# A change to a kernel

A Trainium2 kernel in Tile for eight cores. Each change is traced through the code before it is run; then its result is given, and at the end why.

## The inputs

From the reference program:

~~~python
kernel_name = 'mk_conv_attn_hybrid_d2_conv_nchw256_r4_ddac19'
~~~

The reference program's inputs, by name, type and shape, before any split over the cores:

~~~text
x: bfloat16 [4, 64, 56, 56]
L0_conv_w1c: bfloat16 [32, 64]
L0_conv_b1c: bfloat16 [32]
L0_conv_w2c: bfloat16 [32, 64]
L0_conv_b2c: bfloat16 [32]
L0_conv_w3c: bfloat16 [64, 64]
L0_conv_b3c: bfloat16 [64]
L0_conv_bn1_g: bfloat16 [32]
L0_conv_bn1_b: bfloat16 [32]
L0_conv_bn1_m: bfloat16 [32]
L0_conv_bn1_v: bfloat16 [32]
L0_conv_cw1: bfloat16 [32, 32]
L0_conv_bn2_g: bfloat16 [32]
L0_conv_bn2_b: bfloat16 [32]
L0_conv_bn2_m: bfloat16 [32]
L0_conv_bn2_v: bfloat16 [32]
L0_conv_cw2: bfloat16 [8, 32]
L0_conv_cw2_b: bfloat16 [8]
L1_attn_att_w: bfloat16 [192]
L1_attn_z_w: bfloat16 [64, 128]
L1_attn_z_b: bfloat16 [64]
L1_attn_r_w: bfloat16 [64, 128]
L1_attn_r_b: bfloat16 [64]
L1_attn_f_w: bfloat16 [64, 128]
L1_attn_f_b: bfloat16 [64]
L1_ffn_Wg: bfloat16 [64, 8]
L1_ffn_bg: bfloat16 [8]
L1_ffn_W1: bfloat16 [8, 64, 256]
L1_ffn_b1: bfloat16 [8, 256]
L1_ffn_W2: bfloat16 [8, 256, 64]
L1_ffn_b2: bfloat16 [8, 64]
~~~

## The kernel

This version passes the check below. Parts that the changes do not touch are left out, as marked.

~~~python
import contextlib
import numpy as np
import concourse.bass as bass
from concourse import mybir
AF = mybir.ActivationFunctionType
ALU = mybir.AluOpType
AX = mybir.AxisListType
BF = mybir.dt.bfloat16
HF = mybir.dt.float16
F32 = mybir.dt.float32
NODE = 128
SAFE_LIMIT = 75.0 ** 2 / 128
def input_shard_spec():
    return {"x": (("core_a", "core_b"), None, None, None)}
def _tables():
    p = np.arange(128)
    g, q = p // 32, p % 32
    eye = np.eye(128)
    t = {}
    t["ident"] = eye
    t["pair"] = ((p[:, None] % 64) // 2 == (p[None, :] % 64) // 2).astype(float) / 4
    same = (g[:, None] == g[None, :]).astype(float) / 64
# ... lines 23 to 34 left out
    half = (p[:, None] // 64 == p[None, :] // 64).astype(float) / 64
    t["C2"] = eye - half
    t["C2h"] = (eye - half) * 0.5
    t["J64"] = half
    t["identh"] = eye * 0.5
    t["negbc"] = -((p[:, None] < 64) & (r[:, None] == r[None, :])).astype(float)
# ... lines 41 to 54 left out
def win(t, off, dims):
    a = t[:]
    return bass.AP(tensor=a.tensor, offset=a.offset + off, ap=[list(a.ap[0])] + [list(d) for d in dims])
def dram(t, off, dims):
    a = t[:]
    return bass.AP(tensor=a.tensor, offset=a.offset + off, ap=[list(d) for d in dims])
def _pair_sends(tc, cc, sem, src, dst):
    from concourse.libnrt import PhysicalAddress, get_dma_mask_from_physical, logical_to_physical_core_id
    from concourse.kernels.custom_comms.operand import DstId, remote_transfer
    inc = None
    for arm in tc.SwitchCoreId([mybir.EngineType.Pool], n=NODE):
# ... lines 66 to 74 left out
        cc.remote_dma_fused([remote_transfer(
            dst_ids=[DstId(rid=pa.rid, pnc=pa.pnc)], dma_engine_mask=mask, remote_sem=sem.sem, src=src, dst=dst)])
    return inc
def _slow_attention(tc, PA, xall, xta, pr2, C, slow):
    nc = tc.nc
    V, A, T = nc.vector, nc.scalar, nc.tensor
    mm = T.matmul
    with tc.sbuf_pool(name="slw", bufs=1) as SL:
        qs = SL.tile([64, 1568], HF, name="qs")
        V.tensor_scalar(qs[:], xta[0:64, 0, :], pr2[0:64, 1:2], pr2[0:64, 0:1], op0=ALU.mult, op1=ALU.add)
        res = SL.tile([64, 1568], HF, name="res")
        sc = SL.tile([98, 8, 392], F32, name="sc_f")
        pr = SL.tile([98, 3136], HF, name="pr_f")
        vv = SL.tile([98, 4, 65], HF, name="vv_f")
        V.memset(vv[:, :, 64:65], 1.0)
        with tc.For_i(0, 1568, 98) as q0:
            qc = SL.tile([64, 98], HF, name="qc")
            V.tensor_copy(qc[:], qs[:, bass.ds(q0, 98)])
            for k in range(4):
                ps = PA.tile([98, 3, 512], F32, name="ps_s", tag="sc0")
# ... lines 95 to 97 left out
            nm = SL.tile([98, 1], F32, name="nm")
# ... lines 99 to 101 left out
            acc = SL.tile([98, 65], F32, name="acc_f")
            V.memset(acc[:], 0.0)
            with tc.For_i(0, 3136, 392) as k0:
                kc = SL.tile([64, 392], HF, name="kc")
                V.tensor_copy(kc[:], xall[0:64, bass.ds(k0, 392)])
                pc = SL.tile([98, 392], HF, name="pc_f")
                V.tensor_copy(pc[:], pr[:, bass.ds(k0, 392)])
                pt = PA.tile([98, 4, 256], HF, name="pt_s", tag="sc0")
                for c in range(4):
                    T.transpose(pt[:, c, 0:64], kc[:, 98 * c:98 * c + 98], C("ident", slice(0, 64), 64))
                    T.transpose(pt[:, c, 64:162], pc[:, 98 * c:98 * c + 98], C("ident", slice(0, 98), 98))
                V.tensor_copy(vv[:, :, 0:64], pt[:, :, 0:64])
                pT = SL.tile([98, 4, 98], HF, name="pT")
                V.tensor_copy(pT[:], pt[:, :, 64:162])
                po = PA.tile([98, 65], F32, name="po_s", tag="sc0")
                for c in range(4):
                    mm(po[:], pT[:, c, :], vv[:, c, :], start=c == 0, stop=c == 3)
                V.tensor_tensor(acc[:], acc[:], po[:], op=ALU.add)
            rd = SL.tile([98, 1], F32, name="rd_s")
            V.reciprocal(rd[:], acc[:, 64:65])
            at = SL.tile([98, 64], HF, name="at_s")
            V.tensor_scalar(at[:], acc[:, 0:64], rd[:], None, op0=ALU.mult)
            pa = PA.tile([64, 98], HF, name="pa_s", tag="sc0")
            T.transpose(pa[:], at[:], C("ident", slice(0, 98), 98))
            V.tensor_copy(res[:, bass.ds(q0, 98)], pa[:])
        for h in range(2):
            V.tensor_copy(slow[64 * h:64 * h + 64, :], res[:, 784 * h:784 * h + 784])
def kernel(tc, ins, outs):
    nc = tc.nc
    V, A, T, G, S = nc.vector, nc.scalar, nc.tensor, nc.gpsimd, nc.sync
    act = A.activation
    mm = T.matmul
    tt = V.tensor_tensor
# ... lines 135 to 140 left out
    with st:
        P = st.enter_context(tc.sbuf_pool(name="sb", bufs=1))
        xs = P.tile([128, 34, 56], BF, name="xs")
        xi = x[0]
        ct = P.tile([128, arr.shape[1]], HF, name="ct")
        prow = P.tile([10, 32], BF, name="prow")
        wn = P.tile([128, 64], BF, name="wn")
        mkt = P.tile([128, 1], F32, name="mkt")
        c1 = P.tile([128, 32], BF, name="c1")
        c2 = P.tile([32, 32], BF, name="c2")
        S.dma_start(out=xs[0:64, 3:17, :], in_=xi[:, 0:14, :])
        A.dma_start(out=xs[64:128, 0:17, :], in_=xi[:, 25:42, :])
        G.dma_start(out=ct[:, 0:512], in_=tab[:, 0:512])
        S.dma_start(out=xs[0:64, 17:34, :], in_=xi[:, 14:31, :])
        A.dma_start(out=xs[64:128, 17:31, :], in_=xi[:, 42:56, :])
        for i, n in enumerate(("w1c", "w2c")):
            G.dma_start(out=wn[32 * i:32 * i + 32, :], in_=ins["L0_conv_" + n][:, :])
        G.dma_start(out=wn[64:128, :], in_=ins["L0_conv_w3c"][:, :])
        S.dma_start(out=mkt[:], in_=tmk[bass.ds(pid, 1), :].rearrange("o p -> p o"))
        pn = ["bn1_g", "bn1_v", "bn2_g", "bn2_v", "bn1_b", "bn1_m", "bn2_b", "bn2_m", "b1c", "b2c"]
        for i, n in enumerate(pn):
            (S, S, S, S, S, A, A, A, G, G)[i].dma_start(out=prow[i:i + 1, :], in_=dram(ins["L0_conv_" + n], 0, [[32, 1], [1, 32]]))
        A.preload_act_table_set("natural_log_exp_and_others")
        S.dma_start(out=xs[0:64, 0:3, :], in_=xi[:, 3:0:-1, :])
        A.dma_start(out=xs[64:128, 31:34, :], in_=xi[:, 54:51:-1, :])
        A.dma_start(out=c1[:], in_=dram(ins["L0_conv_cw1"], 0, [[0, 4], [32, 32], [1, 32]]))
        G.dma_start(out=c2[:], in_=dram(ins["L0_conv_cw2"], 0, [[32, 8], [0, 4], [1, 32]]))
        S.dma_start(out=ct[:, 512:], in_=tab[:, 512:])
        def C(n, rows=slice(0, 128), w=128, o=0):
            return ct[rows, off[n] + o:off[n] + o + w]
        eps = P.tile([128, 1], F32, name="eps")
        V.memset(eps[:], 1e-5)
        t1 = P.tile([128, 2, 392], HF, name="t1")
        xta = P.tile([128, 2, 1568], HF, name="xta")
        pr2 = P.tile([128, 8], F32, name="pr2")
        conv = contextlib.ExitStack()
        CP = conv.enter_context(tc.sbuf_pool(name="conv", bufs=1))
        u = CP.tile([128, 392], HF, name="u")
        vp = CP.tile([128, 13, 62], HF, name="vp")
        vs = CP.tile([128, 13, 62], HF, name="vs")
        x3p = CP.tile([128, 2, 13, 62], HF, name="x3p")
        x4 = CP.tile([128, 2, 34, 62], HF, name="x4")
        xres = CP.tile([128, 2, 392], HF, name="xres")
        y2 = CP.tile([128, 49, 392], HF, name="y2")
        w1bd = CP.tile([128, 128], HF, name="w1bd")
        w2bd = CP.tile([128, 32], HF, name="w2bd")
        bias2 = CP.tile([128, 1], F32, name="bias2")
        bb = CP.tile([128, 4], F32, name="bb")
        wt4 = CP.tile([128, 4, 4, 32], HF, name="wt4")
        sx = CP.tile([128, 64], HF, name="sx")
        xf = xs[:].rearrange("p a b -> p (a b)")
        b3row = CP.tile([1, 64], BF, name="b3row")
        S.dma_start(out=b3row[:], in_=dram(ins["L0_conv_b3c"], 0, [[64, 1], [1, 64]]))
        with tc.psum_pool(name="pp", bufs=1, reuse_waits="tile") as PP:
            pairt = CP.tile([128, 128], F32, name="pairt")
            V.tensor_copy(pairt[:], C("pair"))
            br4 = CP.tile([1, 2, 4, 8, 4], BF, name="br4")
            b3v = b3row[:].rearrange("p (h s q) -> p s h q", s=2, q=4)
            for s in range(2):
                G.tensor_copy(br4[:, s], b3v[:, s].unsqueeze(1).to_broadcast([1, 4, 8, 4]))
            wns = CP.tile([128, 2, 64], HF, name="wns")
            V.tensor_copy(wns[:], wn[:].unsqueeze(1).to_broadcast([128, 2, 64]))
            pw = PP.tile([128, 128], HF, name="pw", tag="pm")
            T.transpose(pw[:], wns[:].rearrange("p a b -> p (a b)"), C("ident"))
            wt = CP.tile([128, 128], HF, name="wt")
            V.tensor_scalar(wt[:], pw[:], mkt[:], None, op0=ALU.mult)
            st6 = CP.tile([128, 4, 6], F32, name="st6")
# ... lines 208 to 210 left out
            mv = CP.tile([128, 2], F32, name="mv")
            V.bn_aggr(mv[:], st6[:])
            m2 = CP.tile([128, 1], F32, name="m2")
            tt(m2[:], mv[:, 0:1], mv[:, 0:1], op=ALU.mult)
            tt(mv[:, 1:2], mv[:, 1:2], m2[:], op=ALU.add)
            pg = PP.tile([128, 2], F32, name="pg")
            mm(pg[:], pairt[:], mv[:], start=True, stop=True)
            gm = CP.tile([128, 2], F32, name="gm")
# ... lines 219 to 223 left out
            pr4 = CP.tile([10, 4, 32], BF, name="pr4")
            V.tensor_copy(pr4[:], prow[:].unsqueeze(1).to_broadcast([10, 4, 32]))
            ppr = PP.tile([128, 10], F32, name="ppr", tag="t0")
            mm(ppr[:], pr4[:].rearrange("p a b -> p (a b)"), C("ident", slice(0, 10), 10), start=True, stop=True)
            pr = CP.tile([128, 10], F32, name="pr")
            V.tensor_copy(pr[:], ppr[:])
            inv = CP.tile([128, 2], F32, name="inv")
# ... lines 231 to 233 left out
            tmp = CP.tile([128, 2], F32, name="tmp")
# ... lines 235 to 237 left out
            mean16 = CP.tile([128, 1], HF, name="mean16")
            V.tensor_copy(mean16[:], gm[:, 0:1])
            mean_n = CP.tile([128, 1], HF, name="mean_n")
            V.tensor_scalar(mean_n[:], gm[:, 0:1], -1.0, None, op0=ALU.mult)
            V.tensor_scalar(wt4[:, 0:2], wt[:, 0:64].rearrange("p (k o) -> p k o", k=2).unsqueeze(2).to_broadcast([128, 2, 4, 32]),
                            m2[:], None, op0=ALU.mult)
            for s in range(2):
                V.tensor_scalar(wt4[:, 2 + s].rearrange("p k (h q) -> p k h q", q=4),
                                wt[:, 64:128].rearrange("p (h s q) -> p s h q", s=2, q=4)[:, s].unsqueeze(1).to_broadcast([128, 4, 8, 4]),
                                m2[:], None, op0=ALU.mult)
            pb = PP.tile([128, 4], F32, name="pb", tag="pg")
            for k in range(2):
                mm(pb[:, k:k + 1], wt4[:, k].rearrange("p a b -> p (a b)"), mean16[:], start=True, stop=True, skip_group_check=True)
            tt(bb[:, 0:2], pr[:, 8:10], pb[:, 0:2], op=ALU.subtract)
            V.tensor_scalar(bb[:, 0:2], bb[:, 0:2], inv[:, 0:1], None, op0=ALU.mult)
            tt(bb[:, 0:1], bb[:, 0:1], tmp[:, 0:1], op=ALU.add)
            pu = PP.tile([128, 512], F32, name="pu")
            pv = PP.tile([128, 2, 512], F32, name="pv")
# ... lines 256 to 264 left out
            V.tensor_scalar(vp[:, 0:9, 3:59], pv[:, 0, 0:504].rearrange("p (a b) -> p a b", b=56), inv[:, 0:1], bb[:, 1:2],
                            op0=ALU.mult, op1=ALU.add)
            act(vp[:, 9:13, 3:59], pv[:, 1, 0:224].rearrange("p (a b) -> p a b", b=56), AF.Identity, bias=bb[:, 1:2], scale=inv[:, 0:1])
            vpf, vsf = vp[:].rearrange("p a b -> p (a b)"), vs[:].rearrange("p a b -> p (a b)")
            def pads(r):
                V.tensor_copy(vp[:, r, 0:3], vp[:, r, 6:3:-1])
                V.tensor_copy(vp[:, r, 59:62], vp[:, r, 57:54:-1])
            pads(slice(0, 9))
            V.tensor_copy(vsf[:, 0:557], vpf[:, 1:558])
            pads(slice(9, 13))
            V.tensor_copy(vsf[:, 557:805], vpf[:, 558:806])
            cb = CP.tile([128, 4, 32], HF, name="cb")
            V.scalar_tensor_tensor(cb[:], c1[:].unsqueeze(1).to_broadcast([128, 4, 32]), inv[:, 1:2],
                                   C("bm").rearrange("p (a b) -> p a b", a=4), op0=ALU.mult, op1=ALU.mult)
            pw2_ = PP.tile([128, 128], HF, name="pw2_", tag="t0")
            T.transpose(pw2_[:], cb[:].rearrange("p a b -> p (a b)"), C("ident"))
            act(w1bd[:], pw2_[:], AF.Copy)
            cb2 = CP.tile([32, 4, 32], HF, name="cb2")
            G.tensor_tensor(cb2[:], c2[:].unsqueeze(1).to_broadcast([32, 4, 32]),
                            C("bm2", slice(0, 32)).rearrange("p (a b) -> p a b", a=4), op=ALU.mult)
            pw2 = PP.tile([128, 32], HF, name="pw2", tag="pm")
            T.transpose(pw2[:], cb2[:].rearrange("p a b -> p (a b)"), C("ident", slice(0, 32), 32))
            act(w2bd[:], pw2[:], AF.Copy)
            G.tensor_scalar(sx[:], C("SX", w=64), mkt[:], None, op0=ALU.mult)
            pb2 = PP.tile([128, 2], F32, name="pb2", tag="t0")
            for s in range(2):
                mm(pb2[:, s:s + 1], wt4[:, 2 + s].rearrange("p a b -> p (a b)"), mean_n[:], start=True, stop=False, skip_group_check=True)
                mm(pb2[:, s:s + 1], br4[:, s].rearrange("p a b c -> p (a b c)"), C("ident", slice(0, 1), 1), start=False, stop=True, skip_group_check=True)
            act(bb[:, 2:4], pb2[:], AF.Copy)
        brow = P.tile([5, 64], BF, name="brow")
# ... lines 295 to 297 left out
        arow = P.tile([1, 128], BF, name="arow")
        S.dma_start(out=arow[:], in_=dram(ins["L1_attn_att_w"], 64, [[64, 1], [1, 128]]))
        wg = P.tile([64, 3, 2, 128], BF, name="wg")
        for i, n in enumerate(("z", "r", "f")):
            S.dma_start(out=wg[:, i, 1, :], in_=ins["L1_attn_%s_w" % n][:, :])
        w1s = P.tile([128, 8, 256], BF, name="w1s")
# ... lines 304 to 306 left out
        w2s = P.tile([128, 8, 2, 64], BF, name="w2s")
        for cc_ in range(2):
            S.dma_start(out=w2s[:, :, cc_, :], in_=ins["L1_ffn_W2"][:, 128 * cc_:128 * cc_ + 128, :].rearrange("e h d -> h e d"))
        b1n = P.tile([16, 128], BF, name="b1n")
        S.dma_start(out=b1n[:], in_=ins["L1_ffn_b1"][:, :].rearrange("e (c h) -> (e c) h", c=2))
        b2s = P.tile([8, 64], BF, name="b2s")
        S.dma_start(out=b2s[:], in_=ins["L1_ffn_b2"][:, :])
        wgt = P.tile([128, 16], BF, name="wgt")
# ... lines 315 to 317 left out
        bgb = P.tile([98, 8], BF, name="bgb")
        S.dma_start(out=bgb[:], in_=dram(ins["L1_ffn_bg"], 0, [[0, 98], [1, 8]]))
        a2 = P.tile([1, 2, 64], F32, name="a2")
        ab_ = P.tile([1, 4], F32, name="ab_")
        unsafe_i = P.tile([1, 1], mybir.dt.int32, name="unsafe_i")
        slow = P.tile([128, 784], HF, name="slow")
        srow = P.tile([1, 128], F32, name="srow")
        sfe = P.tile([128, 1], F32, name="sfe")
        prs = P.tile([128, 2], F32, name="prs")
        onef = P.tile([1, 1], F32, name="onef")
# ... lines 328 to 330 left out
        wgT = P.tile([128, 3, 2, 64], BF, name="wgT")
        b1T = P.tile([128, 16], F32, name="b1T")
        vt = P.tile([128, 25, 192], HF, name="vt")
        quads = [(dy, j) for dy in range(7) for j in range(2)]
        NB = 4
        identf = CP.tile([128, 128], F32, name="identf")
        G.tensor_copy(identf[:], C("ident"))
        identb = CP.tile([128, 128], BF, name="identb")
        G.tensor_copy(identb[:], C("ident"))
        mxb = [CP.tile([128, 392], BF, name="mxb%d" % i) for i in range(2)]
        mx = [CP.tile([128, 392], F32, name="mx%d" % i) for i in range(2)]
        mxT = [CP.tile([98, 4, 32], F32, name="mxT%d" % i) for i in range(2)]
# ... lines 343 to 345 left out
        with tc.sbuf_pool(name="wp", bufs=2) as WP, tc.psum_pool(name="pq", bufs=1) as PQ:
            M, Es, Ws, Pd = {}, {}, {}, {}
            pool_q = (0, 2, 8, 11)
            def logits(pl, q, stop):
                dy, j = quads[q]
                for kk in range(4):
                    k = dy * 7 + slot[min(4 * j + kk, 6)]
                    mm(pl[32 * kk:32 * kk + 32, 0:392], w2bd[:], y2[:, k, :], start=True, stop=stop, skip_group_check=True)
            def sub(eng, o, n, src, dy, k0=0):
                eng.tensor_tensor(o.rearrange("p k (a b) -> p k a b", b=56), uv.unsqueeze(1).to_broadcast([128, n, 7, 56]),
                                  win(src, dy * 62 + 2 * k0, [[2, n], [62, 7], [1, 56]]), op=ALU.subtract)
            dt_ = {}
            def diffs(dy):
                de = WP.tile([128, 4, 392], HF, name="de", bufs=3)
                do = dt_[dy] = WP.tile([128, 3, 392], HF, name="do", bufs=3)
                for k0, n in ((0, 4),) if dy else ((0, 2), (2, 2)):
                    sub(V, de[:, k0:k0 + n], n, vp, dy, k0)
                    V.tensor_scalar(de[:, k0:k0 + n], de[:, k0:k0 + n], 0.0, None, op0=ALU.max)
                sub(G if dy else V, do[:], 3, vs, dy)
                for i in range(4):
                    M[dy * 7 + i] = de[:, i, :]
            def diffs2(dy):
                do = dt_[dy]
                V.tensor_scalar(do[:], do[:], 0.0, None, op0=ALU.max)
                for i in range(4, 7):
                    M[dy * 7 + i] = do[:, i - 4, :]
            late = []
            def rowmax(blk, q):
                pl = PQ.tile([128, 512], F32, name="plb", tag="pl", bufs=2) if blk else PM.tile([128, 512], F32, name="plm")
                logits(pl, q, True)
                late.append((blk, q, pl))
            def rowmax2():
                for blk, q, pl in late:
                    m = mx[blk]
                    if q == 2 * NB * blk:
                        V.tensor_copy(m[:], pl[:, 0:392])
                    else:
                        tt(m[:], pl[:, 0:392], m[:], op=ALU.max)
                late.clear()
            def softq(q):
                dy, j = quads[q]
                blk = int(dy >= NB)
                if j == 0:
                    Es[dy] = WP.tile([128, 2, 392], HF, name="E", bufs=7)
                E = Es[dy]
                pl = PQ.tile([128, 512], F32, name="pl", bufs=2)
# ... lines 392 to 395 left out
                if j == 0:
                    Ws[dy] = WP.tile([128, 4, 2, 392], HF, name="w", bufs=5)
# ... lines 398 to 401 left out
                    def load(eng, j0, nj, gs):
                        for g in gs:
                            src = bass.AP(tensor=E[:].tensor, offset=E[g:g + 1, j0:j0 + 1, :].offset, ap=[[4 * st_, 32], [0, 4], [1, 392 * nj]])
                            eng.dma_start(out=w[:, g, j0:j0 + nj, :].rearrange("p a b -> p (a b)"), in_=src)
# ... lines 406 to 414 left out
            def prod(q, half=(0, 1)):
                dy, j = quads[q]
                n = 128 - 32 * j
                pool = q in pool_q
                eng = G if pool else V
                if 0 in half:
                    Pd[q] = WP.tile([128, 2, 1568], HF, name="pdg" if pool else "pd", bufs=2 if pool else 3)
                pd = Pd[q]
                for s in half:
                    xin = win(x4, s * 34 * 62 + dy * 62 + 4 * j, [[62 * 7, 4], [62, 7], [1, 56]])[0:n]
                    win_ = Ws[dy][0:n, :, j, :].rearrange("p g (a b) -> p g a b", b=56)
                    eng.tensor_tensor(pd[0:n, s, :].rearrange("p (g a b) -> p g a b", g=4, b=56), win_, xin, op=ALU.mult)
            def accum(pacc, q, start, stop):
                n = 128 - 32 * quads[q][1]
                for s in range(2):
                    for g in range(4):
                        mm(pacc[32 * g:32 * g + 32, s, 0:392], C("selA", slice(0, n), 32), Pd[q][0:n, s, 392 * g:392 * g + 392],
                           start=start, stop=stop, skip_group_check=True)
            def summed(pS, dy, start, stop):
                for j in range(2):
                    n = 128 - 32 * j
                    for g in range(4):
                        mm(pS[32 * g:32 * g + 32, 0:392], C("selS", slice(0, n), 32, 32 * g), Es[dy][0:n, j, :],
                           start=start and j == 0, stop=stop and j == 1, skip_group_check=True)
            def guard():
                br2 = P.tile([5, 2, 64], BF, name="br2")
                G.tensor_copy(br2[:], brow[:].unsqueeze(1).to_broadcast([5, 2, 64]))
                pgd = PQ.tile([128, 512], F32, name="pgd", tag="pl", bufs=2)
                mm(pgd[:, 0:5], br2[:].rearrange("p a b -> p (a b)"), C("ident", slice(0, 5), 5), start=True, stop=True, skip_group_check=True)
                mm(pgd[:, 6:7], srow[:], onef[:], start=True, stop=True, skip_group_check=True)
                V.tensor_copy(pr2[:, 0:5], pgd[:, 0:5])
                V.tensor_copy(sfe[:], pgd[:, 6:7])
                G.tensor_scalar(pr2[:, 5:7], pr2[:, 3:5], 0.5, None, op0=ALU.mult)
                G.tensor_scalar(prs[:], pr2[:, 0:2], sfe[:], None, op0=ALU.mult)
            def wprep0():
                for i in range(3):
                    G.tensor_copy(wg[:, i, 0, 0:64], wg[:, i, 1, 64:128])
                    G.tensor_copy(wg[:, i, 0, 64:128], wg[:, i, 1, 0:64])
                G.memset(vt[:, :, 64:128], 1.0)
                G.memset(slow[:], 0.0)
            def wprep():
                pgt = PQ.tile([128, 3, 2, 64], BF, name="pgt", tag="pl", bufs=2)
                for i in range(3):
                    for j in range(2):
                        T.transpose(pgt[:, i, j, :], wg[:, i, j, :], identb[0:64, 0:64])
                act(wgT[:], pgt[:], AF.Copy)
                pb1 = PQ.tile([128, 16], BF, name="pb1", tag="pl", bufs=2)
                T.transpose(pb1[:], b1n[:], identb[0:16, 0:16])
                act(b1T[:], pb1[:], AF.Copy)
            def guard0():
                V.tensor_reduce(ab_[:, 0:1], a2[:, 0, :], axis=AX.X, op=ALU.add)
                V.tensor_reduce(ab_[:, 1:2], a2[:, 1, :], axis=AX.X, op=ALU.max)
                G.tensor_scalar(ab_[:, 1:2], ab_[:, 1:2], 64.0, None, op0=ALU.mult)
                G.tensor_tensor(ab_[:, 2:3], ab_[:, 0:1], ab_[:, 1:2], op=ALU.add)
                G.tensor_scalar(ab_[:, 3:4], ab_[:, 2:3], SAFE_LIMIT, None, op0=ALU.is_gt)
                G.tensor_copy(unsafe_i[:], ab_[:, 3:4])
                G.tensor_scalar(ab_[:, 3:4], ab_[:, 3:4], -1.0, 1.0, op0=ALU.mult, op1=ALU.add)
                G.tensor_copy(srow[:], ab_[:, 3:4].to_broadcast([1, 128]))
            def x3proj(s, b):
                px = PQ.tile([128, 512], F32, name="px3", tag="pl", bufs=2)
                r0, nr = vpieces[b]
                for g in range(4):
                    mm(px[32 * g:32 * g + 32, 0:nr * 56], wt4[:, 2 + s, 0, :],
                       xf[:, (7 * g + r0) * 56:(7 * g + r0 + nr) * 56], start=True, stop=True)
                act(x3p[:, s, r0:r0 + nr, 3:59], px[:, 0:nr * 56].rearrange("p (a b) -> p a b", b=56), AF.Copy)
            def x4load():
                x3f = x3p[:].rearrange("p s a b -> p (s a) b")
                G.tensor_copy(x3f[:, :, 0:3], x3f[:, :, 6:3:-1])
                G.tensor_copy(x3f[:, :, 59:62], x3f[:, :, 57:54:-1])
                x4f = x4[:].rearrange("p s a b -> p s (a b)")
                x3e = x3p[:].rearrange("p s a b -> p s (a b)")
                for kk in range(4):
                    for g in range(4):
                        n = 62 * (13 if g == 3 else 7)
                        o = kk if g == 0 else 0
                        S.dma_start(out=x4f[32 * kk:32 * kk + 32, :, 434 * g - kk + o:434 * g - kk + n], in_=x3e[32 * g:32 * g + 32, :, o:n])
            def residual(s):
                px = PQ.tile([128, 512], F32, name="px", tag="pl", bufs=2)
                for g in range(4):
                    mm(px[32 * g:32 * g + 32, 0:392], sx[:, 32 * s:32 * s + 32],
                       xf[:, (3 + 7 * g) * 56:(10 + 7 * g) * 56], start=True, stop=True)
                act(xres[:, s], px[:, 0:392], AF.Identity, bias=bb[:, 2 + s:3 + s])
            def combine1(blk):
                pt = PQ.tile([98, 4, 128], F32, name="pt", tag="pl", bufs=2)
                for c in range(4):
                    T.transpose(pt[:, c, :], mx[blk][:, 98 * c:98 * c + 98], identf[:])
                V.tensor_reduce(mxT[blk][:], pt[:].rearrange("p c (k g) -> p c g k", k=4), axis=AX.X, op=ALU.max)
                if blk:
                    tt(mxT[1][:], mxT[1][:], mxT[0][:], op=ALU.max)
                mxh = WP.tile([98, 4, 2, 32], BF, name="mxh")
                V.tensor_copy(mxh[:, :, 0, :], mxT[blk][:])
                tt(mxh[:, :, 1, :], mxT[blk][:], mxh[:, :, 0, :], op=ALU.subtract)
                return mxh
            def urgent(f, *a):
                with tc.high_priority():
                    return f(*a)
            def combine2(blk, mxh):
                pt2 = PQ.tile([64, 392], BF, name="pt2", tag="pl", bufs=2)
                for c in range(4):
                    T.transpose(pt2[:, 98 * c:98 * c + 98], mxh[:, c].rearrange("p a b -> p (a b)"), identb[0:98, 0:98])
                V.tensor_copy(mxb[blk][0:64, :], pt2[:])
            ET = mybir.EngineType
            with tc.manual_schedule(engines={ET.PE, ET.Activation, ET.DVE}):
# ... lines 518 to 520 left out
                PM = pm.enter_context(tc.psum_pool(name="pm", bufs=2, side="right"))
# ... lines 522 to 535 left out
                for k in range(0, 49, 2):
                    n = min(2, 49 - k)
                    py = P1.tile([128, 2, 512], F32, name="py")
# ... lines 539 to 542 left out
                    m = 0
                    while bg and m < 2 and (bg[0][0] + 1) * 7 <= k:
                        bg.pop(0)[1]()
                        m += 1
                    if k == 30:
# ... lines 548 to 550 left out
                        paccA = P2.tile([128, 2, 512], F32, name="paccA")
                    if ahead2 < 7 and k + 4 >= 7 * ahead2:
                        diffs2(ahead2)
                        ahead2 += 1
                    for f in plan.get(k, []):
                        f()
                    if ahead < 7 and k + (6 if ahead == 6 else 12) >= 7 * ahead:
                        diffs(ahead)
                        ahead += 1
# ... lines 560 to 570 left out
                softq(9)
                accum(paccA, 1, True, False)
                accum(paccA, 0, False, False)
                prod(8)
                prod(4)
                softq(10)
                softq(11)
                accum(paccA, 3, False, False)
                prod(5)
                softq(12)
                softq(13)
                accum(paccA, 4, False, False)
                prod(6)
                accum(paccA, 5, False, False)
                prod(7)
                accum(paccA, 2, False, False)
                prod(11)
                accum(paccA, 6, False, False)
                residual(0)
                residual(1)
                wprep()
                unsafe = nc.values_load(unsafe_i[0:1, 0:1], min_val=0, max_val=1)
                pSA = P3.tile([128, 512], F32, name="pSA")
                pSB = P3.tile([128, 512], F32, name="pSB")
                paccB = P3.tile([128, 2, 512], F32, name="paccB")
                pal = PQ.tile([128, 512], F32, name="pal", tag="pl", bufs=2)
                mm(pal[:, 0:392], C("selS", slice(0, 64)), mxb[0][0:64, :], start=True, stop=False)
                mm(pal[:, 0:392], C("nselS", slice(0, 64)), mxb[1][0:64, :], start=False, stop=True)
                al = WP.tile([128, 392], HF, name="al", bufs=1)
                act(al[:], pal[:, 0:392], AF.Exp)
                accum(paccA, 7, False, True)
                for dy in range(NB):
                    summed(pSA, dy, dy == 0, dy == NB - 1)
                prod(9)
                for dy in range(NB, 7):
                    summed(pSB, dy, dy == NB, False)
                accum(paccB, 9, True, False)
                prod(10)
                sA = WP.tile([128, 392], HF, name="sA", bufs=1)
                tt(sA[:], pSA[:, 0:392], al[:], op=ALU.mult)
                mm(pSB[:, 0:392], C("ident"), sA[:], start=False, stop=True, skip_group_check=True)
                rS = WP.tile([128, 392], F32, name="rS", bufs=1)
                act(rS[:], pSB[:, 0:392], AF.Ln)
                act(rS[:], rS[:], AF.Exp, scale=-1.0)
                accum(paccB, 10, False, False)
                aA = WP.tile([128, 2, 392], HF, name="aA", bufs=1)
                tt(aA[:], paccA[:, :, 0:392], al[:].unsqueeze(1).to_broadcast([128, 2, 392]), op=ALU.mult)
                for s in range(2):
                    mm(paccB[:, s, 0:392], C("ident"), aA[:, s, :], start=False, stop=False, skip_group_check=True)
                prod(12)
                accum(paccB, 12, False, False)
                accum(paccB, 8, False, False)
                prod(13)
                accum(paccB, 11, False, False)
                accum(paccB, 13, False, True)
                tn = WP.tile([128, 2, 392], HF, name="tn", bufs=1)
                tt(tn[:], paccB[:, :, 0:392], rS[:].unsqueeze(1).to_broadcast([128, 2, 392]), op=ALU.mult)
                tt(t1[:], tn[:], xres[:], op=ALU.add)
                p23.close()
        conv.close()
        AT = st.enter_context(tc.sbuf_pool(name="att", bufs=1))
        ET = mybir.EngineType
        sq = AT.tile([128, 2, 2, 196], BF, name="sq")
        rs = AT.tile([128, 2, 196], F32, name="rs")
        xn = AT.tile([128, 2, 2, 196], HF, name="xn")
        t1b = [AT.tile([128, 392], HF, name="t1b%d" % b) for b in range(2)]
        qt = AT.tile([128, 1568], HF, name="qt")
        def queries(k):
            V.tensor_scalar(qt[:, 392 * k:392 * k + 392], xta[:, 0, 392 * k:392 * k + 392], prs[:, 1:2], prs[:, 0:1], op0=ALU.mult, op1=ALU.add)
        warm = AT.tile([1, 1], F32, name="warm")
        with tc.psum_pool(name="p3", bufs=2) as P3, tc.manual_schedule(engines={ET.PE, ET.Activation, ET.DVE}):
            half = [slice(196 * f, 196 * f + 196) for f in range(2)]
            pcs = [P3.tile([128, 2, 256], F32, name="pc_") for f in range(2)]
            pvs = [P3.tile([128, 512], F32, name="pvar") for f in range(2)]
            def busy(rhs, n):
                for _ in range(n):
                    mm(pvs[0][:, 196:512], C("ident"), rhs, start=True, stop=True, skip_group_check=True)
            for f in range(2):
                for so in range(2):
                    for si in range(2):
                        mm(pcs[f][:, so, 0:196], C("Csame" if so == si else "Cdiff"), t1[:, si, half[f]], start=si == 0, stop=si == 1)
                act(sq[:, f], pcs[f][:, :, 0:196], AF.Square)
            for f in range(2):
                for s in range(2):
                    mm(pvs[f][:, 0:196], C("J32"), sq[:, f, s, :], start=s == 0, stop=s == 1)
                act(rs[:, f, :], pvs[f][:, 0:196], AF.Ln, bias=eps[:])
            busy(t1[:, 0, 0:316], 5)
            for f in range(2):
                act(rs[:, f, :], rs[:, f, :], AF.Exp, scale=-0.5)
                tt(xn[:, f], pcs[f][:, :, 0:196], rs[:, f, :].unsqueeze(1).to_broadcast([128, 2, 196]), op=ALU.mult)
            act(warm[:], rs[0:1, 1, 195:196], AF.Tanh)
            xo = xta[:, 0, :].rearrange("p (g n) -> p g n", g=4)
            prl = [P3.tile([128, 2, 512], F32, name="prl%d" % k, bufs=1) for k in range(2)]
            for f in range(2):
                for k in range(2):
                    for s in range(2):
                        for g in (2 * k, 2 * k + 1):
                            mm(prl[k][:, g % 2, half[f]], C("R%d" % s, slice(32 * g, 32 * g + 32)), xn[32 * g:32 * g + 32, f, s, :],
                               start=s == 0, stop=s == 1, skip_group_check=True)
            busy(xn[:, 1].rearrange("p a b -> p (a b)")[:, 0:316], 9)
            act(xo[:, 0:2, :], prl[0][:, :, 0:392], AF.Copy)
            V.tensor_copy(xo[:, 2:4, :], prl[1][:, :, 0:392])
            queries(0)
        with tc.collective(replica_groups=[list(range(8))], shared_outs=[xta[:, 1, :]], sems=1, stream="pair") as cc:
            inc = _pair_sends(tc, cc, cc.sems[0], xta[:, 0, :], xta[:, 1, :])
            cc.wait_inc(cc.sems[0], inc, acquire=[xta[:, 1, :]])
        tl = lambda n, shape, dt: [AT.tile(shape, dt, name=n + str(b)) for b in range(2)]
        xh = tl("xh", [128, 392], HF)
        cat = tl("cat", [128, 2, 392], HF)
        for b in range(2):
            for h in range(2):
                src = 784 * h + 392 * b
                G.tensor_copy(xh[b][64 * h:64 * h + 64, :], xta[64 * h:64 * h + 64, 0, src:src + 392])
                o = 64 * (1 - h)
                G.tensor_copy(cat[b][o:o + 64, h, :], xta[o:o + 64, 0, src:src + 392])
        zrf = tl("zrf", [128, 3, 392], HF)
        ab = tl("ab", [128, 2, 392], HF)
# ... lines 688 to 692 left out
        gat = AT.tile([128, 2, 8, 392], BF, name="gat")
        ot = AT.tile([128, 2, 392], BF, name="ot")
        xall = xta[:].rearrange("p a b -> p (a b)")
        with tc.psum_pool(name="pa", bufs=1) as PA, tc.psum_pool(name="pb_", bufs=1) as PB, tc.psum_pool(name="ps_", bufs=1) as PS, tc.sbuf_pool(name="pp_", bufs=3) as PX, \
                tc.collective(replica_groups=[list(range(8))], shared_outs=[gat[:]], sems=2, stream="gather") as cc, \
                tc.manual_schedule(engines={ET.PE, ET.Activation, ET.DVE}):
            def slot(i):
                return PA.tile([128, 3 - i % 2, 512], F32, name="sc", tag="sc%d" % (i % 2))
            def side(shape, dt=F32):
                return PS.tile(shape, dt, name="sd", tag="sd")
            def values(c0, c1_):
                pvt = side([128, 13, 64], HF)
                for c in range(c0, c1_):
                    n = 128 if c < 24 else 64
                    T.transpose(pvt[0:n, c - c0, :], xall[0:64, 128 * c:128 * c + n], C("ident", slice(0, 64), 64))
                yield
                nf = min(c1_, 24) - c0
                o = win(vt, c0 * 192, [[192, nf], [128, 2], [1, 64]])
                V.tensor_scalar(o, pvt[:, 0:nf, :].unsqueeze(2).to_broadcast([128, nf, 2, 64]), sfe[:], None, op0=ALU.mult)
                if c1_ == 25:
                    V.tensor_scalar(win(vt, 24 * 192, [[128, 2], [1, 64]])[0:64], pvt[0:64, 24 - c0, :].unsqueeze(1).to_broadcast([64, 2, 64]),
                                    sfe[0:64, :], None, op0=ALU.mult)
            groups = [g for i in range(0, 25, 5) for g in ([i, i + 1, i + 2], [i + 3, i + 4])]
            steps = [(qb, gr) for qb in (0, 2, 1, 3) for gr in groups]
            scs, pac = {}, {}
            def scores(i):
                qb, gr = steps[i]
                scs[i] = sc = slot(i)
                for j, c in enumerate(gr):
                    rr = slice(64 * (c % 2), 64 * (c % 2) + 64)
                    for o in (0, 64):
                        k = 128 * c + (o if c < 24 else 0)
                        mm(sc[o:o + 64, j, 0:392], xall[rr, k:k + 64], qt[rr, 392 * qb:392 * qb + 392], start=True, stop=True)
            def probs(i):
                qb, gr = steps[i]
                pe = PX.tile([128, 3, 392], BF, name="pe")
                act(pe[:, 0:len(gr), :], scs.pop(i)[:, :, 0:392], AF.Exp)
                return pe
            def attend(i, pe):
                qb, gr = steps[i]
                h, b = divmod(qb, 2)
                if gr[0] == 0:
                    pac[qb] = [PB.tile([128, 512], F32, name="pacc2", tag="acc%d" % o) for o in range(2)]
                pacc = pac[qb]
                for j, c in enumerate(gr):
                    if c > 22:
                        n = 128 if c < 24 else 64
                        mm(pacc[0][:, 0:392], vt[0:n, c, 64 * h:64 * h + 128], pe[0:n, j, :], start=False, stop=c == 24, skip_group_check=True)
                        continue
                    for o in (0, 64):
                        for m in range(2):
                            mm(pacc[o // 64][64 * m:64 * m + 64, 0:392], vt[o:o + 64, c, 64 * h + 64 * m:64 * h + 64 * m + 64], pe[o:o + 64, j, :],
                               start=c == 0, stop=c == 22 and o == 64, skip_group_check=True)
                if gr[-1] == 22:
                    av = avs[qb] = PX.tile([128, 392], F32, name="av", bufs=2)
                    V.tensor_copy(av[:], pacc[1][:, 0:392])
                if gr[-1] == 24:
                    tt(avs[qb][:], pacc[0][:, 0:392], avs[qb][:], op=ALU.add)
            avs = {}
            def norm(qb, f):
                h, b = divmod(qb, 2)
                nu = slice(64 * h, 64 * h + 64)
                de = slice(64 - 64 * h, 128 - 64 * h)
                fs = slice(196 * f, 196 * f + 196)
                av = avs[qb]
                rd = PX.tile([128, 196], F32, name="rd", bufs=2)
                V.reciprocal(rd[nu, :], av[de, fs])
                e = V if qb == 3 and f else G
                e.tensor_tensor(rd[nu, :], av[nu, fs], rd[nu, :], op=ALU.mult)
                e.tensor_tensor(cat[b][nu, h, fs], rd[nu, :], slow[nu, 392 * b + 196 * f:392 * b + 196 * f + 196], op=ALU.add)
            def terms(b):
                return [("1", t1b[b][:]), ("h", ab[b][:, 0, :]), ("h", ab[b][:, 1, :])]
            def gate(b, i):
                pz = side([128, 512])
                for h in range(2):
                    mm(pz[64 * h:64 * h + 64, 0:392], wgT[:, i, h, :], cat[b][:, h, :], start=True, stop=True)
                yield
                if i == 0:
                    act(zrf[b][:, 0, :], pz[:, 0:392], AF.Tanh, bias=pr2[:, 2:3])
                else:
                    act(zrf[b][:, i, :], pz[:, 0:392], AF.Tanh, bias=pr2[:, 4 + i:5 + i], scale=0.5)
                    o = xh[b][:] if i == 1 else zrf[b][:, 0, :]
                    V.scalar_tensor_tensor(ab[b][:, i - 1, :], zrf[b][:, i, :], 1.0, o, op0=ALU.add, op1=ALU.mult)
            res = {}
            def residue(b):
                r = res[b] = PX.tile([128, 392], F32, name="res", bufs=2)
                G.tensor_tensor(r[:], ab[b][:, 0, :], ab[b][:, 1, :], op=ALU.add)
                G.tensor_scalar(r[:], r[:], 0.5, None, op0=ALU.mult)
                G.tensor_tensor(r[:], r[:], t1b[b][:], op=ALU.add)
            def center(b):
                pc2 = side([128, 512])
                for i, (w, a) in enumerate(terms(b)):
                    mm(pc2[:, 0:392], C("C2" if w == "1" else "C2h"), a, start=i == 0, stop=i == 2)
                yield
                act(sq2[b][:], pc2[:, 0:392], AF.Square)
                V.tensor_copy(cen[b][:], pc2[:, 0:392])
            route_ = {}
            def route(b):
# ... lines 791 to 797 left out
                nw = lambda n, s=[98, 8], dt=F32: PX.tile(s, dt, name=n, bufs=1)
# ... lines 799 to 815 left out
            def route1(b):
                rb, y, lr = route_[b]
                nw = lambda n, s=[98, 8], dt=F32: PX.tile(s, dt, name=n, bufs=1)
# ... lines 819 to 834 left out
            def route_th(b):
                rb, nw, dd, ge, se, bc = route_[b]
                th = ths[b] = nw("th", [98, 8, 1])
                act(th[:], dd[:], AF.Tanh, scale=0.5)
            def route2(b):
                rb, nw, dd, ge, se, bc = route_[b]
                th = ths[b]
                w2_ = nw("w2_", [98, 8, 1])
                V.tensor_scalar(w2_[:], th[:], -0.5, 0.5, op0=ALU.mult, op1=ALU.add)
                tt(ge[:], ge[:], bc(th[:]), op=ALU.mult)
                tt(ge[:], ge[:], bc(w2_[:]), op=ALU.add)
                wd = nw("wd", [98, 8, 8], HF)
                tt(wd[:], ge[:], se[:], op=ALU.mult)
                route_[b] = (rb, wd)
            def spread(b):
                rb = route_[b][0]
                pr_ = side([128, 512])
                rbf = rb[:].rearrange("p (c h) n -> p c (h n)", h=2)
                for c in range(4):
                    mm(pr_[:, 98 * c:98 * c + 98], rbf[:, c, :], C("ident", slice(0, 98), 98), start=True, stop=True, skip_group_check=True)
                yield
                tt(xn2[b][:], cen[b][:], pr_[:, 0:392], op=ALU.mult)
            def weights(b):
                rb, wd = route_[b]
                pw_ = side([8, 2, 392], HF)
                for h in range(2):
                    for c in range(4):
                        T.transpose(pw_[:, h, 98 * c:98 * c + 98], wd[:, 2 * c + h, :], C("ident", slice(0, 98), 98))
                yield
                V.tensor_copy(wrow[b][:], pw_[:])
                ps_ = wrow[b][:].ap[0][0]
                for e in range(8):
                    src = bass.AP(tensor=wrow[b][:].tensor, offset=wrow[b][e:e + 1].offset, ap=[[ps_, 1], [0, 128], [1, 784]])
                    (S, G)[e % 2].dma_start(out=wbe[b][:, e].rearrange("p h n -> p (h n)"), in_=src)
            phs, hgs, hws, pos, oas = {}, {}, {}, {}, {}
            ffn = [(b, e, c) for b in range(2) for e in range(8) for c in range(2)]
            def ffn_in(i):
                b, e, c = ffn[i]
                phs[i] = ph = slot(i)
                if i in idle and i % 2 == 0:
                    for o in (0, 64):
                        mm(ph[o:o + 64, 2, 0:392], w1s[o:o + 64, 0, 0:64], xn2[0][o:o + 64, :], start=True, stop=True)
                for h in range(2):
                    for o in (0, 64):
                        mm(ph[o:o + 64, h, 0:392], w1s[64 * h:64 * h + 64, e, 128 * c + o:128 * c + o + 64], xn2[b][64 * h:64 * h + 64, :], start=True, stop=True)
            def ffn_act(i):
                b, e, c = ffn[i]
                hg = hgs[i] = PX.tile([128, 2, 392], HF, name="hg", bufs=9)
                act(hg[:], phs.pop(i)[:, 0:2, 0:392], AF.Gelu, bias=b1T[:, 2 * e + c:2 * e + c + 1])
            def ffn_mul(i):
                b, e, c = ffn[i]
                hg = hgs.pop(i)
                hw = hws[i] = PX.tile([128, 2, 392], HF, name="hw", bufs=7)
                tt(hw[:], hg[:], wbe[b][:, e, :, :], op=ALU.mult)
            def ffn_begin(b):
                po = pos[b] = [PB.tile([128, 512], F32, name="po", tag="acc%d" % o) for o in range(2)]
                for h in range(2):
                    mm(po[0][64 * h:64 * h + 64, 0:392], b2s[:], wrow[b][:, h, :], start=True, stop=False, skip_group_check=True)
            def ffn_out(i):
                b, e, c = ffn[i]
                po = pos[b]
                hw = hws.pop(i)
                for h in range(2):
                    if e + c == 8:
                        mm(po[0][64 * h:64 * h + 64, 0:392], w2s[:, e, c, :], hw[:, h, :], start=False, stop=True, skip_group_check=True)
                        continue
                    for o in (0, 64):
                        mm(po[o // 64][64 * h:64 * h + 64, 0:392], w2s[o:o + 64, e, c, :], hw[o:o + 64, h, :],
                           start=e + c == 0 and o == 64, stop=e == 7 and o == 64, skip_group_check=True)
                if e == 7 and c == 0:
                    oas[b] = PX.tile([128, 392], F32, name="oa", bufs=1)
                    tt(oas[b][:], po[1][:, 0:392], res[b][:], op=ALU.add)
                if e == 7 and c == 1:
                    tt(ot[:, b, :], po[0][:, 0:392], oas[b][:], op=ALU.add)
                    incs[b] = cc.remote_dma_broadcast_einops(gat[:, b], ot[:, b, :], remote_sem=cc.sems[b], repeat="R p f -> S p R f")
                    if b:
                        store(b)
            incs = {}
            def store(b):
                cc.wait_inc(cc.sems[b], incs[b], acquire=[gat[:, b]])
                for h in range(2):
                    for f in range(2):
                        o = outs[0][:, :, :, :].rearrange("n c (f k) w -> f c n (k w)", f=2)[f][:, :, 784 * h + 392 * b:784 * h + 392 * b + 392]
                        (S, A)[f if b else 0].dma_start(out=o, in_=gat[64 * h:64 * h + 64, b, f:8:2, :])
            def attn(i):
                scores(i)
                yield
                pe = probs(i)
                yield
                attend(i, pe)
                for f in hooks.get(("a", i), ()):
                    f()
# ... lines 927 to 930 left out
            for j, tm in enumerate(slots):
                muls.setdefault(tm, []).append(j)
                to = max(to, tm + (1 if j > 24 else 2), 7 if j < 16 else 22)
                while len(outs_.get(to, ())) == (2 if j > 7 else 1):
                    to += 1
                outs_.setdefault(to, []).append(j)
            def expert(i):
                ffn_in(i)
                yield
                ffn_act(i)
                yield
                for f in hooks.get(("f", i), ()):
                    f()
                for j in muls.get(i + 1, ()):
                    ffn_mul(j)
                for j in outs_.get(i + 1, ()):
                    ffn_out(j)
            def run(n, mk, sides, early_):
                sides, items, open_ = dict(sides), {}, []
                for j in range(-2, n + 1):
                    if 0 <= j < n:
                        next(items[j], None)
                    while open_:
                        next(open_.pop(), None)
                    early = early_ and j >= 0
                    if early and j >= 1:
                        next(items[j - 1], None)
                    def side_():
                        if j in sides:
                            f, *args = sides[j]
                            open_.append(f(*args))
                            next(open_[0])
                    if early:
                        side_()
                    if j + 2 < n:
                        items[j + 2] = mk(j + 2)
                        next(items[j + 2])
                    if not early:
                        side_()
                        if j >= 1:
                            next(items[j - 1], None)
            def resid(b):
                ptb = side([128, 512])
                for h in range(2):
                    g = 2 * h + b
                    for s in range(2):
                        mm(ptb[64 * h:64 * h + 64, 0:392], C("R%d" % s, slice(32 * g, 32 * g + 32), 64),
                           t1[32 * g:32 * g + 32, s, :], start=s == 0, stop=s == 1, skip_group_check=True)
                yield
                V.tensor_copy(t1b[b][:], ptb[:, 0:392])
            with tc.If(unsafe > 0):
                _slow_attention(tc, PA, xall, xta, pr2, C, slow)
            hooks = {}
            def hook(k, i, f, *args):
                hooks.setdefault((k, i), []).append(lambda: f(*args))
            for i, qb in ((2, 2), (4, 1), (5, 3)):
                hook("a", i - 1, queries, qb)
            for i, qb in ((9, 0), (19, 2), (32, 1)):
                hook("a", i, norm, qb, 0)
                hook("a", i + 1, norm, qb, 1)
            hook("a", 31, route1, 0)
            hook("a", 32, residue, 0)
            hook("a", 34, route_th, 0)
            hook("a", 35, route2, 0)
            run(40, attn, {-1: (values, 0, 12), 3: (values, 12, 25), 6: (resid, 0), 8: (resid, 1), 24: (gate, 0, 0), 25: (gate, 0, 1), 26: (gate, 0, 2),
                           28: (center, 0), 30: (route, 0), 34: (spread, 0), 38: (weights, 0)}, True)
            A.preload_act_table_set("gelu_and_others")
            hook("f", 0, norm, 3, 0)
            hook("f", 9, residue, 1)
# ... lines 1000 to 1005 left out
            hook("f", 26, store, 0)
            run(32, expert, {4: (gate, 1, 0), 5: (gate, 1, 1), 6: (gate, 1, 2), 7: (center, 1), 8: (route, 1), 11: (spread, 1), 16: (weights, 1)}, False)
            for i in range(33, 37):
                for j in muls.get(i, ()):
# ... lines 1010 to 1013 left out
~~~

## The check

Each version is built for the chip and then run in the instruction-level simulator with its race detector on. The run must end, and the outputs must be finite and agree with the reference within bounds. A version can fail by a data race, a semaphore race, a deadlock, NaN or inf, wrong values, a read of memory that it has not written, or a refusal by the build. The simulator fills memory that was never written with NaN and refuses most reads of bytes that still belong to an earlier tile. Tile gives a tile its slot at its first write; tiles of one tag take their slots in the order in which the code first writes them, while other ready work may be reordered; a deadlock over slots is found when the kernel is built. The race detector takes semaphore waits and drains, with what follows from them, as order. Queue order serves between TensorE's matmuls and transposes, except in the row-tile case below; on another engine it does not order a compute instruction's write after an earlier compute instruction's read, whatever the distance. It also counts as data races, when nothing orders them, two engines on one PSUM bank and 32-partition quadrant, reads included; two matmuls from different row tiles of one tiling mode into one bank and quadrant; and two Pool instructions in which different Q7 cores both read or both write the same 16 partitions, the cores being counted from each operand's start partition. A wait on an engine's compute instruction covers its earlier compute instructions. Most reads of SBUF or PSUM bytes last written under another tensor's name are refused, padding included.

## Change 1, to the kernel above

~~~diff
--- before.py
+++ after.py
@@ -621,11 +621,11 @@
                 accum(paccB, 12, False, False)
                 accum(paccB, 8, False, False)
                 prod(13)
-                accum(paccB, 11, False, False)
-                accum(paccB, 13, False, True)
-                tn = WP.tile([128, 2, 392], HF, name="tn", bufs=1)
-                tt(tn[:], paccB[:, :, 0:392], rS[:].unsqueeze(1).to_broadcast([128, 2, 392]), op=ALU.mult)
-                tt(t1[:], tn[:], xres[:], op=ALU.add)
+                accum(paccB, 13, False, False)
+                accum(paccB, 11, False, True)
+                for f in range(2):
+                    h = slice(196 * f, 196 * f + 196)
+                    tt(t1[:, :, h], paccB[:, :, h], rS[:, h].unsqueeze(1).to_broadcast([128, 2, 196]), op=ALU.mult)
                 p23.close()
         conv.close()
         AT = st.enter_context(tc.sbuf_pool(name="att", bufs=1))
@@ -647,14 +647,15 @@
                     mm(pvs[0][:, 196:512], C("ident"), rhs, start=True, stop=True, skip_group_check=True)
             for f in range(2):
                 for so in range(2):
-                    for si in range(2):
-                        mm(pcs[f][:, so, 0:196], C("Csame" if so == si else "Cdiff"), t1[:, si, half[f]], start=si == 0, stop=si == 1)
+                    for src in (xres, t1):
+                        for si in range(2):
+                            mm(pcs[f][:, so, 0:196], C("Csame" if so == si else "Cdiff"), src[:, si, half[f]], start=si == 0 and src is xres, stop=si == 1 and src is t1, skip_group_check=True)
                 act(sq[:, f], pcs[f][:, :, 0:196], AF.Square)
             for f in range(2):
                 for s in range(2):
                     mm(pvs[f][:, 0:196], C("J32"), sq[:, f, s, :], start=s == 0, stop=s == 1)
                 act(rs[:, f, :], pvs[f][:, 0:196], AF.Ln, bias=eps[:])
-            busy(t1[:, 0, 0:316], 5)
+            busy(xres[:, 0, 0:316], 5)
             for f in range(2):
                 act(rs[:, f, :], rs[:, f, :], AF.Exp, scale=-0.5)
                 tt(xn[:, f], pcs[f][:, :, 0:196], rs[:, f, :].unsqueeze(1).to_broadcast([128, 2, 196]), op=ALU.mult)
~~~

### Trace

1. The diff, hunk by hunk.
- Accumulation tail: `accum(paccB, 13, ...)` now precedes `accum(paccB, 11, ...)`, and the stop flag moves to quad 11.
- `tn` (WP) is removed. Two VectorE products write `t1[:, :, h]` directly from `paccB` (PSUM, two banks) and `rS` (SBUF, fp32), for columns 0:196 and 196:392. The addition of `xres` is removed.
- Centering: each `pcs[f][:, so, 0:196]` now takes four matmuls, two with `xres` and two with `t1`, instead of two with `t1`.
- `busy` reads `xres[:, 0, 0:316]` instead of `t1`.
- The declaration of `xres`, `conv.close()` and `resid` stay.

2. Does the swapped order break the `paccB` accumulation? `accum(paccB, 9, True, False)` comes first and carries start; 10, the identity product with `aA`, 12, 8, 13 and 11 follow. For quad 13, `quads[13]` is (6, 1), so n = 128 − 32 = 96; for quad 11 it is (5, 1), also n = 96. Both use rows 0:96 of `selA` and of `Pd`, and both set start False. `Pd[13]` is written by `prod(13)` just above, on VectorE since 13 is not in `pool_q`. `Pd[11]` is written by `prod(11)` on Pool, much earlier in the text. The Trainium skill's PSUM page says that a matmul without the first flag adds where the bit is set and that the last flag has no observable effect on hardware. The sum is the same set of terms, so the swap closes.

3. Are the new products legal? Trip f = 0 reads `paccB[:, :, 0:196]`, shape [128, 2, 196] with pitch 512 fp32, and `rS[:, 0:196]` broadcast to the same shape. Trip f = 1 reads 196:392. One tensor input is in PSUM and one in SBUF, and both outputs are fp16 in SBUF. The two trips write disjoint columns and together cover all 392 of both halves. Both are tracked reads of `paccB` after its last matmul, before `p23.close()`. `rS` is written by the Ln and Exp activations above. This closes; t1 is now attention·1/S alone.

4. Do the four-matmul groups disturb each other? `pcs[f]` is [128, 2, 256] fp32 = 2048 bytes, one bank. For f = 0, so = 0: `xres` si = 0 has start True; `xres` si = 1, `t1` si = 0 and `t1` si = 1 have start False; stop is on the last. Then so = 1 starts at column 256 and clears the bank's bits, but the so = 0 group is already complete and its data stays, since only bits are cleared. f = 1 uses the other buffer. The sum is Csame·(xres + t1) + Cdiff·(xres + t1) by linearity, equal up to fp16 rounding to the old product on the combined value. So `sq`, `rs`, `xn` and the path through `prl` into `xta` keep their meaning, provided `xres` can still be read here.

5. Who holds `xres` at those reads? `xres = CP.tile([128, 2, 392], HF, name="xres")` belongs to pool `conv`. It is written by `residual(0)` and `residual(1)`. `conv.close()` runs, then `AT` is opened, and only afterwards come the matmuls and `busy` that read `xres`. In the old text its last reader was the `t1` addition, before the close; `t1` itself is `P.tile`, which lives on. So the new reads use a tile after its pool has closed, when its 1568 bytes may go to an AT tile.

6. Does that give a foreign read? If slots were laid down in declaration order, `xres` would follow u 784, vp 1612, vs 1612, x3p 3224 and x4 8432 = 15664 bytes, and the AT tile there would be around `zrf`: sq 1568, rs 1568, xn 1568, t1b 1568, qt 3136, warm, xh 1568, cat 3136 come to about 14.1 KB. `zrf` is written only in `gate`, far downstream of the `xres` matmuls through `xn`, `xta` and `cat`. But the print does not show that slots are laid down in declaration order, so the address is not certain from it. A release waits for all of a tile's accessors; how it treats accesses traced after the close is not shown. If an early AT tile such as `sq` had to wait for `xres`, the PE's later f = 1 reads of `xres` behind `sq` could even close a wait cycle; that too rests on the unseen placement. This is a real hazard, open between a refusal, a foreign read and a wait cycle, and not certain from the printed lines.

7. Who else reads `t1`? In `resid(b)`: `mm(ptb[64 * h:64 * h + 64, 0:392], C("R%d" % s, ...), t1[32 * g:32 * g + 32, s, :], start=s == 0, stop=s == 1, ...)`, then `V.tensor_copy(t1b[b][:], ptb[:, 0:392])`. Is `xres` added anywhere on this route? There are two matmuls per h, both on `t1`, no `xres`, and `resid` is not in the diff. `run(40, ...)` calls it at sides 6 and 8, for b = 0 and 1.

8. What does `t1b` feed? `terms(b)` gives `("1", t1b[b][:])` to `center`, and `residue` does `G.tensor_tensor(r[:], r[:], t1b[b][:], op=ALU.add)`, from which `oas` and `ot` are formed, broadcast and stored to the output. `xres` is the projected input plus bias from `residual`: `act(xres[:, s], px[:, 0:392], AF.Identity, bias=bb[:, 2 + s:3 + s])`. Its absence removes a full-size residual term from the second norm, the routing and the final sum. No printed line restores it. The numbers stay finite, and this holds for every schedule and every element.

9. The remaining places. `busy(xres[:, 0, 0:316], 5)` writes `pvs[0][:, 196:512]`, 316 columns, and nothing reads them. Its data does not matter, but its operand shares the lifetime question of step 5. Queue order on PE covers its writes against the J32 matmuls; the `Ln` read of `pvs[0]` by ScalarE against it is ordered by the bank dependency Tile tracks within a tensor. The left-out parts of `route` cannot put `xres` back into `t1b` without a print of it, and none is guessed at.

10. Weighing. The certain fault is the lost residual: `t1` no longer contains `xres`, yet `resid` still takes `t1` as the whole. The late use of `xres` after `conv.close()` may be met earlier as a refusal, a foreign read or a wait cycle, but that depends on release and placement that the lines do not show. The forecast is finite, wrong outputs.

Verdict before the run: it gives wrong values (chance of passing: 3 in 100).

### Result

The version deadlocked.

~~~text
concourse.bass_interp.DeadlockException: Deadlock detected!
Core 0, ins I-1117, BassTilePoolBoundary (release boundary of pool conv) from kernel.py::630 deadlocked waiting for instruction I-1162, InstMatmult from kernel.py::647 to complete in instruction I-1117
Core 0, ins I-1117, BassTilePoolBoundary (release boundary of pool conv) from kernel.py::630 deadlocked waiting for instruction I-1164, InstMatmult from kernel.py::647 to complete in instruction I-1117
Core 0, ins I-1117, BassTilePoolBoundary (release boundary of pool conv) from kernel.py::630 deadlocked waiting for instruction I-2951, BassTileRelease from test.py::541 to start in instruction I-1117
Core 0, ins I-1118, BassTilePoolBoundary (alloc boundary of pool att) from kernel.py::631 deadlocked waiting for instruction I-1117, BassTilePoolBoundary (release boundary of pool conv) from kernel.py::630 to complete in instruction I-1118
Core 0, ins I-1145, InstActivation from kernel.py::653 deadlocked waiting for instruction I-1118, BassTilePoolBoundary (alloc boundary of pool att) from kernel.py::631 to complete in instruction I-1145
Core 0, ins I-1154, InstActivation from 
~~~

## Trying a fix

The message is cut, but three links of its cycle are printed. The release boundary of `conv` (line 630) waits for matmuls I-1162 and I-1164 of line 647, the `busy` matmuls that now read `xres`, a `CP` tile. The `att` alloc boundary I-1118 waits for I-1117, and the activation I-1145 of line 653, writing `sq`, waits for I-1118. On PE, `busy` stands behind the J32 matmuls, which need `sq`. The new `busy` and centering reads of `xres` after `conv.close()` set this off; step 6 left such a cycle open. Steps 7 and 8 also hold: `resid` takes `t1` without `xres`. A repair can keep `xres` live to `resid` and add it there. Pool `P` outlives both uses, whereas a later `conv.close()` would hold all of `conv`.

~~~diff
--- before.py
+++ after.py
@@ -181,5 +181,5 @@
         x3p = CP.tile([128, 2, 13, 62], HF, name="x3p")
         x4 = CP.tile([128, 2, 34, 62], HF, name="x4")
-        xres = CP.tile([128, 2, 392], HF, name="xres")
+        xres = P.tile([128, 2, 392], HF, name="xres")
         y2 = CP.tile([128, 49, 392], HF, name="y2")
         w1bd = CP.tile([128, 128], HF, name="w1bd")
@@ -975,7 +975,8 @@
                 for h in range(2):
                     g = 2 * h + b
-                    for s in range(2):
-                        mm(ptb[64 * h:64 * h + 64, 0:392], C("R%d" % s, slice(32 * g, 32 * g + 32), 64),
-                           t1[32 * g:32 * g + 32, s, :], start=s == 0, stop=s == 1, skip_group_check=True)
+                    for src in (xres, t1):
+                        for s in range(2):
+                            mm(ptb[64 * h:64 * h + 64, 0:392], C("R%d" % s, slice(32 * g, 32 * g + 32), 64),
+                               src[32 * g:32 * g + 32, s, :], start=s == 0 and src is xres, stop=s == 1 and src is t1, skip_group_check=True)
                 yield
                 V.tensor_copy(t1b[b][:], ptb[:, 0:392])
~~~

With `xres` in `P`, the `conv` boundary waits for nothing behind `att`, so the cycle is gone. `resid` now sums four products per half in one PSUM group; each group stays on row tile g and its own quadrants, and linearity restores the old `t1b` up to fp16 rounding. `P` grows by 1568 bytes, offset by `conv` in the first phase; the printed later tiles suggest room. Space hidden in left-out lines or a second ordering fault is the remaining risk, and a small one. Chance of passing: 90 in 100.

The patched version passed the check.

The run confirms that the patched version builds, without the deadlock, and passes the check; it was not run on a chip. The patch cures the fault. It also carries the `resid` addition, and no run tested either hunk alone, so wrong values without that addition are not proven. It gives up 1568 bytes per partition, held with `P` to the end, and `resid` issues four matmuls per half instead of two.

## Why change 1 failed

The message shows the deciding rule: the boundary left by `conv.close()` waits also for accesses traced after the close, and the next pool's alloc boundary waits for it. The centering matmuls on `xres` read late too, but need no `att` tile, so by this rule they alone close no ring. The try names them beside `busy` as what set the deadlock off, which is too broad. No run had them without `busy`. Before the change `busy` read `t1`, a `P` tile, and the last read of `xres` came before the close.

On a chip. The build stops while the instructions are being ordered, so no program exists and nothing reaches a chip.

The trace in hindsight. Step 6 asked the right question and closed it wrongly: "that too rests on the unseen placement". No address matters. The alloc boundary of `att` waits for the whole `conv` pool, whichever bytes `sq` gets. The same wait rules out step 5's "its 1568 bytes may go to an AT tile" while a read of `xres` is still to come, and with it the foreign read that step 6 left open. Step 6 also put the cycle on "the PE's later f = 1 reads of `xres` behind `sq`". Those centering matmuls come before every J32 matmul and read no `att` tile.

Step 9 had the matmuls that count, `busy(xres[:, 0, 0:316], 5)`, but left them as a lifetime question. Following them back through the J32 matmuls to Square, and from there to `AT`, opened after `conv.close()`, would have shown the ring.

Step 10 then put a fault visible only at run time above one met in the build. The lost residual of steps 7 and 8 is a sound reading, but wrong values from it were not run. The patched version adds `xres` in `resid`, so it does not have that fault. The byte sums in step 6 recount correctly but decide nothing.

To carry over. When a change adds an access to a tile after its pool has been closed, trace whether that access must follow, by engine order or data, a use of a tile of a pool whose alloc boundary waits for the closed one, as the pool opened next in the same memory does here. If it must, the release boundary and the alloc boundary close a ring, whatever the addresses.
